# A change to a kernel

A Trainium2 kernel in raw Bass. Each change is traced through the code before it is run; then its result is given, and at the end why.

## The inputs

From the reference program:

~~~python
kernel_name = 'mk_macaron_d1_jaxref_r8_382a0a'
~~~

The reference program's inputs, by name, type and shape:

~~~text
L0_attn_x: float32 [1, 1024, 256]
L0_attn_Wq: float32 [256, 256]
L0_attn_Wk: float32 [256, 64]
L0_attn_Wv: float32 [256, 64]
L0_attn_Wo: float32 [256, 256]
L0_attn_bo: float32 [256]
L0_ffn_router_weight: float32 [8, 256]
L0_ffn_e_score_correction_bias: float32 [8]
L0_ffn_gate_w: float32 [8, 176, 256]
L0_ffn_up_w: float32 [8, 176, 256]
L0_ffn_down_w: float32 [8, 256, 176]
L0_ffn_shared_gate_w: float32 [352, 256]
L0_ffn_shared_up_w: float32 [352, 256]
L0_ffn_shared_down_w: float32 [256, 352]
~~~

## The kernel

This version passes the check below. Parts that the changes do not touch are left out, as marked.

~~~python
from contextlib import ExitStack
import concourse.bass as bass
from concourse import mybir
F32 = mybir.dt.float32
F32R = mybir.dt.float32r
BF16 = mybir.dt.bfloat16
I32 = mybir.dt.int32
ALU = mybir.AluOpType
ACT = mybir.ActivationFunctionType
AX_X = mybir.AxisListType.X
P = 128
T = 1024
TT = T // P
H = 256
HC = H // P
E = 8
NG = 4
I_MOE = 176
I_SHARED = 352
SH_BLOCKS = -(-I_SHARED // P)
RT_BLOCKS = E * I_MOE // P
BLOCKS = SH_BLOCKS + RT_BLOCKS
HALF = 512
STEPS = 2 * BLOCKS
LAST = BLOCKS - 2
GU = 4 * P
WB = GU + H
SCALE = 2.5
EPS = 1e-5
HEADS = 16
KV = 4
QG = HEADS // KV
D = 16
UNITS = TT * KV
QK_SCALE = 0.25
NEG = -1e30
GR = 2 * D
C_WQ = 0
C_WK = C_WQ + HC * QG * P
C_WV = C_WK + HC * P
C_WO = C_WV + HC * KV * D
C_RW = C_WO + QG * H
C_END = C_RW + HC * E
def macaron_kernel(nc, x_in, w_blocks, w_small, row_kind, router_bias, out_bias, out):
    with ExitStack() as ctx:
        def sb(name, shape, dt=F32, stack=ctx):
            return stack.enter_context(nc.sbuf_tensor(name, shape, dt))
        def sem(name):
            return ctx.enter_context(nc.semaphore(name))
        psum = ctx.enter_context(nc.psum_tensor("psum", [P, 8, 512], F32))
        bank = [psum[:, i, :] for i in range(8)]
# ... lines 52 to 54 left out
        wraw = sb("wraw", [P, BLOCKS, WB])
        wh = sb("wh", [P, 2, WB], F32R)
        wl = sb("wl", [P, 2, WB], F32R)
        ah = sb("ah", [P, C_RW], F32R)
        al = sb("al", [P, C_RW], F32R)
        rw = sb("rw", [P, HC, 2, E], F32R)
        ident = sb("ident", [P, P])
# ... lines 62 to 74 left out
        nt = sb("nt", [P, 2, TT])
        r8 = sb("r8", [P, 8, TT * E])
        r4 = sb("r4", [P, 4, TT * NG])
        r16 = sb("r16", [P, 2, TT * NG * NG])
        tie4 = sb("tie4", [P, NG, NG])
        tie8 = sb("tie8", [P, E, E])
        cwt = sb("cwt", [TT * E, P])
        with ExitStack() as ffn_stack:
            cwb = sb("cwb", [P, RT_BLOCKS + 1, T], F32, ffn_stack)
            act_h = sb("act_h", [P, 4, HALF], F32, ffn_stack)
            hh = sb("hh", [P, 4, HALF], F32R, ffn_stack)
            hl = sb("hl", [P, 4, HALF], F32R, ffn_stack)
        with ExitStack() as attn_stack:
            qs = sb("qs", [P, QG, T], F32R, attn_stack)
            qh = sb("qh", [P, 2, HALF], F32R, attn_stack)
# ... lines 90 to 100 left out
            prob = sb("prob", [P, 2, QG * P], F32, attn_stack)
            pall = sb("pall", [P, 2, 2, QG * P], F32R, attn_stack)
            pcur = sb("pcur", [P, 2, 2, QG * P], F32R, attn_stack)
            idle_p = sb("idle_p", [P, 4], F32, attn_stack)
            idle = sb("idle", [P, 1], F32, attn_stack)
            psums = sb("psums", [P, 2, KV, QG], F32, attn_stack)
            rsums = sb("rsums", [P, KV, QG], F32, attn_stack)
            rexp = sb("rexp", [P, QG, KV, GR], F32, attn_stack)
            rden = sb("rden", [P, QG * P], F32, attn_stack)
            att = sb("att", [P, QG * P], F32, attn_stack)
            oh = sb("oh", [P, QG * P], F32R, attn_stack)
            ol = sb("ol", [P, QG * P], F32R, attn_stack)
        wsm = cwb[:, 0:3, :].rearrange("p a b -> p (a b)")
        xn = act_h[:, :, :].rearrange("p a (b n) -> p (a b) n", n=H)
        cw_dram = nc.dram_tensor("cw_dram", (TT * E, P), F32, kind="Internal").ap()
        s_x = [sem(f"s_x{k}") for k in range(2)]
        s_w = [sem(f"s_w{k}") for k in range(3)]
        s_small = sem("s_small")
        s_router = sem("s_router")
        s_rh = sem("s_rh")
        s_rl = sem("s_rl")
        s_const = sem("s_const")
        s_pool = sem("s_pool")
        s_ah = sem("s_ah")
        s_al = sem("s_al")
        s_dve = sem("s_dve")
        s_ve = sem("s_ve")
# ... lines 128 to 133 left out
        s_lp = sem("s_lp")
        s_logit = sem("s_logit")
        s_er = sem("s_er")
        s_cw = sem("s_cw")
        s_cwt = sem("s_cwt")
        s_cwc = sem("s_cwc")
        s_cwd = sem("s_cwd")
        s_cwb = [sem(f"s_cwb{k}") for k in range(3)]
        s_ones = sem("s_ones")
        s_guh = sem("s_guh")
        s_gul = sem("s_gul")
# ... lines 145 to 150 left out
        s_h = sem("s_h")
# ... lines 152 to 181 left out
        s_rd = sem("s_rd")
        s_rexp = sem("s_rexp")
        s_rt = sem("s_rt")
        s_rden = sem("s_rden")
        s_att = sem("s_att")
        s_oh = sem("s_oh")
        s_ol = sem("s_ol")
        s_wo = sem("s_wo")
        s_x2 = sem("s_x2")
        s_out = sem("s_out")
        PAIRS = TT // 2
        block = ctx.enter_context(nc.Block())
        def block_cols(b, a, z):
            if isinstance(b, int):
                return wraw[:, b, a:z]
            return wraw[:, bass.ds(b, 1), a:z].rearrange("p a n -> p (a n)")
        def diagonal(v, k):
            return v[:, k, :].rearrange("p (g n) -> p g n", g=KV)[:, :, 0:GR]
        def expert_runs(b):
            at, runs = 0, []
            while at < P:
                e = (b * P + at) // I_MOE
                n = min(P - at, (e + 1) * I_MOE - b * P - at)
                runs.append((at, n, e))
                at += n
            return runs
        def stage_of(b):
            return (b > 0) + (b > 4)
        N_CWB = [sum(len(expert_runs(b)) for b in range(RT_BLOCKS) if stage_of(b) == k) for k in range(3)]
        @block.sync
        def _(sp):
            x_tiles = x_in.rearrange("a (t p) h -> p (a t) h", p=P)
            sp.dma_start(x[:, 0:4, :], x_tiles[:, 0:4, :]).then_inc(s_x[0], 16)
            sp.dma_start(wraw[:, 0, :], w_blocks[:, 0, :]).then_inc(s_w[0], 16)
            sp.dma_start(x[:, 4:8, :], x_tiles[:, 4:8, :]).then_inc(s_x[1], 16)
            sp.dma_start(wraw[:, 1, :], w_blocks[:, 1, :]).then_inc(s_w[1], 16)
            sp.dma_start(wsm[:, C_RW:C_END], w_small[:, C_RW:C_END]).then_inc(s_router, 16)
            sp.dma_start(kinds[:], row_kind).then_inc(s_const, 16)
            sp.dma_start(rbias[:], router_bias.partition_broadcast(P)).then_inc(s_const, 16)
            sp.dma_start(obias[:], out_bias.partition_broadcast(P)).then_inc(s_const, 16)
            sp.dma_start(wraw[:, 2:5, :], w_blocks[:, 2:5, :]).then_inc(s_w[2], 16)
            sp.dma_start(wsm[:, 0:C_RW], w_small[:, 0:C_RW]).then_inc(s_small, 16)
            for b in range(5, BLOCKS, 3):
                sp.dma_start(wraw[:, b:b + 3, :], w_blocks[:, b:b + 3, :]).then_inc(s_w[2], 16)
            def combine_weights(f):
                sp.wait_ge(s_cwc, f + 1)
                sp.dma_start(cw_dram, cwt[:]).then_inc(s_cwd, 16)
                sp.wait_ge(s_cwd, 16 * (f + 1))
                rows = cw_dram.rearrange("(e t) p -> e (t p)", e=E)
                if f == 0:
                    sp.wait_ge(s_al, 1)
                for b in range(RT_BLOCKS):
                    for at, n, e in expert_runs(b):
                        sp.dma_start(cwb[at:at + n, b + 1, :], rows[e, :].partition_broadcast(n)).then_inc(s_cwb[stage_of(b)], 16)
            def to_places(i, k, first=False):
                if not first:
                    sp.wait_ge(s_qs, 2 * QG)
                    sp.wait_ge(s_kl, 2)
                    sp.wait_ge(s_qk, 4 * i - 4)
                alone = isinstance(i, int) and i == 0
                a = P if alone else 0
                w = slice(0, P) if alone else bass.ds(i * P - P, 2 * P)
                sp.dma_start(qring[:, k, :].rearrange("p (h q) -> p h q", h=QG).bitcast(F32), qs[:, :, bass.ds(i * P, P)].bitcast(F32)).then_inc(s_ring[k], 16)
                sp.dma_start(khring[:, k, a:2 * P].bitcast(F32), kh[:, w].bitcast(F32)).then_inc(s_ring[k], 16)
                sp.dma_start(klring[:, k, a:2 * P].bitcast(F32), kl[:, w].bitcast(F32)).then_inc(s_ring[k], 16)
                if not first:
                    sp.wait_ge(s_vcl, 4)
                    sp.wait_ge(s_av, 4 * i - 4)
                for dst, src in ((vprev, vc), (vdiff, vdc)):
                    v = src[:, bass.ds(i, 1), :, :].rearrange("p a g w -> p (a g) w")
                    sp.dma_start(diagonal(dst, k).bitcast(F32), v.bitcast(F32)).then_inc(s_vr[k], 16)
            combine_weights(0)
            sp.wait_ge(s_qs, QG)
            sp.wait_ge(s_kl, 1)
            sp.wait_ge(s_vcl, 2)
            to_places(0, 0, True)
            to_places(1, 1, True)
            with sp.Fori(1, TT // 2) as j:
                for k in range(2):
                    to_places(2 * j + k, k)
            combine_weights(1)
            out_tiles = out.rearrange("a (t p) h -> p (a t) h", p=P)
            for b in range(PAIRS):
                sp.wait_ge(s_fin, PAIRS + b + 1)
                sp.dma_start(out_tiles[:, 2 * b:2 * b + 2, :], x[:, 2 * b:2 * b + 2, :]).then_inc(s_out, 16)
            sp.wait_ge(s_out, 16 * PAIRS)
        @block.gpsimd
        def _(pool):
            pool.memset(ident[:], 0.0).then_inc(s_pool, 1)
            pool.memset(zeros[:], 0.0)
            pool.memset(negs[:, 0:P], 1.0 / 32)
# ... lines 273 to 275 left out
            pool.wait_ge(s_pool, 3)
            pool.affine_select(out=ident[:], in_=ident[:], compare_op=ALU.not_equal, fill=1.0, base=0,
                               pattern=[[-1, P]], channel_multiplier=1).then_inc(s_pool, 1)
            pool.affine_select(out=tie4[:], in_=tie4[:], compare_op=ALU.is_gt, fill=0.0, base=0,
# ... lines 280 to 288 left out
            def low_gate_up(b, r, n):
                pool.wait_ge(s_guh, n)
                pool.tensor_tensor(wl[:, r, 0:GU], block_cols(b, 0, GU), wh[:, r, 0:GU].bitcast(F32),
                                   ALU.subtract).then_inc(s_gul, 1)
            def low_down(b, r, n):
                pool.wait_ge(s_dwh, n)
                pool.tensor_tensor(wl[:, r, GU:WB], block_cols(b, GU, WB), wh[:, r, GU:WB].bitcast(F32),
                                   ALU.subtract).then_inc(s_dwl, 1)
            def first_low_parts(f):
                for b in range(2):
                    low_gate_up(b, b, BLOCKS * f + b + 1)
                    low_down(b, b, BLOCKS * f + b + 1)
            def low_parts(f):
                n = BLOCKS * f + 1
                low_gate_up(2, 0, n + 2)
                with pool.Fori(1, LAST // 2) as j:
                    for k in range(2):
                        low_gate_up(2 * j + k + 1, 1 - k, n + 2 * j + k + 1)
                        low_down(2 * j + k, k, n + 2 * j + k)
                low_gate_up(LAST + 1, 1, n + LAST + 1)
                low_down(LAST, 0, n + LAST)
                low_down(LAST + 1, 1, n + LAST + 1)
            first_low_parts(0)
            pool.wait_ge(s_rh, 1)
            pool.tensor_tensor(rw[:, :, 1, :], wsm[:, C_RW:C_END].rearrange("p (c e) -> p c e", c=HC),
                               rw[:, :, 0, :].bitcast(F32), ALU.subtract).then_inc(s_rl, 1)
            pool.wait_ge(s_ah, 1)
            pool.tensor_tensor(al[:], wsm[:, 0:C_RW], ah[:].bitcast(F32), ALU.subtract).then_inc(s_al, 1)
            pool.wait_ge(s_al, 1)
            pool.memset(cwb[:, 0, :], 1.0).then_inc(s_ones, 1)
            low_parts(0)
            pool.memset(vf[:, 0, :, :], 0.0)
            pool.memset(vc[:, 0, :, :].bitcast(F32), 0.0).then_inc(s_vz, 1)
            pool.wait_ge(s_vz, 1)
            for h in range(2):
                a, z = h * TT // 2, (h + 1) * TT // 2
                pool.wait_ge(s_v, h + 1)
                pool.tensor_tensor(vd[:, a:z], vf[:, a + 1:z + 1, :, :], vf[:, a:z, :, :], ALU.subtract).then_inc(s_vd, 1)
                pool.wait_ge(s_vch, 2 * h + 1)
                pool.tensor_tensor(vc[:, a + 1:z + 1, :, D:GR], vf[:, a + 1:z + 1, :, :],
                                   vc[:, a + 1:z + 1, :, 0:D].bitcast(F32), ALU.subtract).then_inc(s_vcl, 1)
                pool.wait_ge(s_vch, 2 * h + 2)
                pool.tensor_tensor(vdc[:, a:z, :, D:GR], vd[:, a:z], vdc[:, a:z, :, 0:D].bitcast(F32),
                                   ALU.subtract).then_inc(s_vcl, 1)
            first_low_parts(1)
            pool.wait_ge(s_const, 48)
            def own_tile(j, k, first=False):
                u, s = 8 * j + k, k % 2
                if not (first and k < 2):
                    pool.wait_ge(s_av, u - 1)
                pool.wait_ge(s_pal, u + 1)
                pool.tensor_tensor(idle_p[:, k % 4:k % 4 + 1], kinds[:, 0:1], kinds[:, 1:2], ALU.add)
                pool.affine_select(out=pcur[:, s, :, :].rearrange("p w (h q) -> p (w h) q", h=QG),
                                   in_=pall[:, s, :, :].rearrange("p w (h q) -> p (w h) q", h=QG),
                                   compare_op=ALU.is_ge, fill=0.0, base=0,
                                   pattern=[[0, 2 * QG], [1, P]], channel_multiplier=-1).then_inc(s_pm, 1)
            def heads_low(i):
                pool.wait_ge(s_oh, i + 1)
                if not (isinstance(i, int) and i == 0):
                    pool.wait_ge(s_wo, i)
                pool.tensor_tensor(ol[:], att[:], oh[:].bitcast(F32), ALU.subtract).then_inc(s_ol, 1)
                xs = x[:, i, :] if isinstance(i, int) else x[:, bass.ds(i, 1), :].rearrange("p a n -> p (a n)")
                pool.tensor_tensor(xs, xs, obias[:], ALU.add).then_inc(s_xb, 1)
            def unit_pair(j, first=False):
                for k in range(8):
                    if k == 6:
                        heads_low(2 * j)
                    if k == 2 and not first:
                        heads_low(2 * j - 1)
                    own_tile(j, k, first)
            unit_pair(0, True)
            with pool.Fori(1, TT // 2) as j:
                unit_pair(j)
            heads_low(TT - 1)
            low_parts(1)
        @block.scalar
        def _(act):
            def prep(p):
                act.preload_act_table_set("natural_log_exp_and_others")
                for h in range(2):
                    ts = slice(h * TT // 2, (h + 1) * TT // 2)
                    act.wait_ge(s_ve, 2 * p + h + 1)
                    act.activation(lnv[:, ts], ve[:, ts], ACT.Ln).then_inc(s_ln, 1)
                    act.wait_ge(s_ln, 4 * p + 2 * h + 1)
                    act.activation(rs[:, ts], lnv[:, ts], ACT.Exp, scale=-0.5).then_inc(s_ln, 1)
                    for b in (2 * h, 2 * h + 1):
                        act.wait_ge(s_xt, PAIRS * p + b + 1)
                        act.activation(xh[:, :, 2 * P * b:2 * P * (b + 1)],
                                       bank[b].rearrange("p (c n) -> p c n", c=HC), ACT.Copy).then_inc(s_xh, 1)
            def high_gate_up(b, r, last):
                if last is not None:
                    act.wait_ge(s_u, last + 1)
                act.activation(wh[:, r, 0:GU], block_cols(b, 0, GU), ACT.Copy).then_inc(s_guh, 1)
            def high_down(b, r, last):
                if last is not None:
                    act.wait_ge(s_down, last + 1)
                act.activation(wh[:, r, GU:WB], block_cols(b, GU, WB), ACT.Copy).then_inc(s_dwh, 1)
            def half_step(f, j, k, first=False, last=False):
                s = STEPS * f + 4 * j + k
                act.wait_ge(s_g, s + 1)
                if not first:
                    act.wait_ge(s_hl, s - 3)
                act.activation(act_h[:, k, :], bank[4 + 2 * (k % 2)], ACT.Silu).then_inc(s_silu, 1)
                if first:
                    if k == 3:
                        high_gate_up(2, 0, s - 1)
                elif last:
                    if k == 0:
                        high_gate_up(LAST + 1, 1, s - 1)
                elif k % 2 == 0:
                    high_gate_up(2 * j + k // 2 + 1, (k // 2 + 1) % 2, s - 1)
                act.wait_ge(s_h, s + 1)
                if not first:
                    act.wait_ge(s_down, s - 3)
                act.activation(hh[:, k, :], act_h[:, k, :], ACT.Copy).then_inc(s_hh, 1)
                if last:
                    if k < 2:
                        high_down(LAST + k, k, s - 2)
                elif k % 2 == 0 and not first:
                    high_down(2 * j + k // 2, k // 2, s - 2)
            def first_blocks(f, b):
                if f == 0:
                    act.wait_ge(s_w[b], 16)
                high_gate_up(b, b, STEPS * f - 2 + b if f else None)
                high_down(b, b, STEPS * f - 2 + b if f else None)
            def ffn(f):
                half_step(f, 0, 0, first=True)
                half_step(f, 0, 1, first=True)
                act.wait_ge(s_logit, f + 1)
                act.activation(r8[:, 0, :], r8[:, 1, :], ACT.Exp, scale=-1.0).then_inc(s_er, 1)
                if f == 0:
                    act.wait_ge(s_small, 16)
                    act.activation(ah[:], wsm[:, 0:C_RW], ACT.Copy).then_inc(s_ah, 1)
                    act.wait_ge(s_w[2], 16 * 4)
                half_step(f, 0, 2, first=True)
                half_step(f, 0, 3, first=True)
                act.wait_ge(s_cwt, f + 1)
                act.activation(cwt[:], bank[3][0:TT * E, 0:P], ACT.Copy).then_inc(s_cwc, 1)
                with act.Fori(1, LAST // 2) as j:
                    for k in range(4):
                        half_step(f, j, k)
                for k in range(4):
                    half_step(f, LAST // 2, k, last=True)
            act.preload_act_table_set("natural_log_exp_and_others")
            first_blocks(0, 0)
            prep(0)
            first_blocks(0, 1)
            act.wait_ge(s_router, 16)
            act.activation(rw[:, :, 0, :], wsm[:, C_RW:C_END].rearrange("p (c e) -> p c e", c=HC), ACT.Copy).then_inc(s_rh, 1)
            ffn(0)
            prep(1)
            for h in range(2):
                a, z = h * TT // 2, (h + 1) * TT // 2
                act.wait_ge(s_kp, h + 1)
                act.activation(kh[:, HALF * h:HALF * (h + 1)], bank[4], ACT.Copy).then_inc(s_kh, 1)
                act.wait_ge(s_v, h + 1)
                act.activation(vc[:, a + 1:z + 1, :, 0:D], vf[:, a + 1:z + 1, :, :], ACT.Copy).then_inc(s_vch, 1)
                act.wait_ge(s_vd, h + 1)
                act.activation(vdc[:, a:z, :, 0:D], vd[:, a:z], ACT.Copy).then_inc(s_vch, 1)
                for g in range(QG):
                    n = QG * h + g
# ... lines 450 to 452 left out
                    b = bank[5 + g % 2]
                    act.activation(qh[:, n % 2, :], b, ACT.Copy, scale=QK_SCALE)
                    act.activation(qb[:, n % 2, :], b, ACT.Copy, scale=kinds[:, 0:1]).then_inc(s_qb, 1)
            for b in range(2):
                first_blocks(1, b)
            def unit(j, k, first=False):
                u = 8 * j + k
# ... lines 460 to 476 left out
            def probs_high(u, s, first):
                act.wait_ge(s_pt, u + 1)
                if not first:
                    act.wait_ge(s_av, u - 1)
                act.activation(pall[:, s, 0, :], bank[4], ACT.Copy).then_inc(s_pah, 1)
            def inverse_sums(i):
                act.wait_ge(s_rt, i + 1)
                if not (isinstance(i, int) and i == 0):
                    act.wait_ge(s_att, i)
                act.activation(rden[:], bank[7], ACT.Copy).then_inc(s_rden, 1)
            def heads_high(i):
                act.wait_ge(s_att, i + 1)
                if not (isinstance(i, int) and i == 0):
                    act.wait_ge(s_wo, i)
                act.activation(oh[:], att[:], ACT.Copy).then_inc(s_oh, 1)
            for k in range(8):
                unit(0, k, True)
# ... lines 494 to 502 left out
        def _(pe):
            def prep(p, h):
                if p == 0:
                    pe.wait_ge(s_pool, 6)
                for b in (2 * h, 2 * h + 1):
                    pe.wait_ge(s_xn, PAIRS * p + b + 1)
                    for c in range(HC):
                        for t in range(2):
                            at = (2 * c + t) * P
                            i = pe.transpose(bank[b][:, at:at + P], xn[:, 2 * b + t, c * P:(c + 1) * P], ident[:])
                    i.then_inc(s_xt, 1)
            def product(dst, left, right, n_left=None, first=True):
                pairs = [(0, 0), (0, 1), (1, 0)]
                chunks = len(left[0])
                for c in range(chunks):
                    for n, (a, b) in enumerate(pairs):
                        i = pe.matmul(dst, left[a][c], right[b][c], start=first and c == 0 and n == 0,
                                      stop=c == chunks - 1 and n == 2, skip_group_check=not first)
                return i
            def cols(w, at, n):
                return [w[:, at + c * n:at + (c + 1) * n] for c in range(HC)]
            def gate_up(f, j, k, t, r, first=False):
                s = STEPS * f + 4 * j + k
                if first:
                    pe.wait_ge(s_xl, PAIRS * 2 * f + 2 * t + 2)
                pe.wait_ge(s_gul, BLOCKS * f + 2 * j + r + 1)
                if not (first and k < 2):
                    pe.wait_ge(s_h, s - 1)
                for n, sm in ((0, s_g), (1, s_u)):
                    left = [[w[:, r, (2 * n + c) * P:(2 * n + c + 1) * P] for c in range(HC)] for w in (wh, wl)]
                    right = [[v[:, c, HALF * t:HALF * (t + 1)] for c in range(HC)] for v in (xh, xl)]
                    product(bank[4 + 2 * (k % 2) + n], left, right).then_inc(sm, 1)
            def down(f, j, k, t, r):
                pe.wait_ge(s_dwl, BLOCKS * f + 2 * j + r + 1)
                pe.wait_ge(s_hl, STEPS * f + 4 * j + k + 1)
                for tt in range(4):
                    tile_ = 4 * t + tt
                    dst = bank[tile_ // 2][:, (tile_ % 2) * H:(tile_ % 2 + 1) * H]
                    left = [[v[:, k, tt * P:(tt + 1) * P]] for v in (hh, hl)]
                    right = [[w[:, r, GU:WB]] for w in (wh, wl)]
                    i = product(dst, left, right, first=False)
                i.then_inc(s_down, 1)
            def open_sums(banks):
                for b in banks:
                    pe.matmul(bank[b], zeros[:, 0:P], zeros[:], start=True, stop=False, skip_group_check=True)
            def logits():
                for t in range(TT):
                    for n in range(2 * HC):
                        v, c = (xh, xl)[n // HC], n % HC
                        i = pe.matmul(bank[3][:, t * 2 * E:(t + 1) * 2 * E], v[:, c, t * P:(t + 1) * P],
                                      rw[:, c, :, :].rearrange("p a e -> p (a e)"), start=n == 0, stop=n == 2 * HC - 1)
                i.then_inc(s_lp, 1)
            def ffn(f):
                gate_up(f, 0, 0, 0, 0, True)
                gate_up(f, 0, 1, 0, 1, True)
                if f == 0:
                    pe.wait_ge(s_rl, 1)
                pe.wait_ge(s_xl, PAIRS * (2 * f + 1))
                logits()
                open_sums((0, 1))
                down(f, 0, 0, 0, 0)
                gate_up(f, 0, 2, 1, 0, True)
                down(f, 0, 1, 0, 1)
                gate_up(f, 0, 3, 1, 1, True)
                pe.wait_ge(s_cw, f + 1)
                pe.transpose(bank[3][0:TT * E, 0:P], r8[:, 6, :], ident[:]).then_inc(s_cwt, 1)
                pe.wait_ge(s_cwc, f + 1)
                open_sums((2, 3))
                gate_up(f, 1, 0, 0, 0)
                down(f, 0, 2, 1, 0)
                gate_up(f, 1, 1, 1, 0)
                down(f, 0, 3, 1, 1)
                def rest_of_pair(j):
                    gate_up(f, j, 2, 0, 1)
                    down(f, j, 0, 0, 0)
                    gate_up(f, j, 3, 1, 1)
                    down(f, j, 1, 1, 0)
                with pe.Fori(1, LAST // 2 - 1) as j:
                    rest_of_pair(j)
                    gate_up(f, j + 1, 0, 0, 0)
                    down(f, j, 2, 0, 1)
                    gate_up(f, j + 1, 1, 1, 0)
                    down(f, j, 3, 1, 1)
                z = LAST // 2
                rest_of_pair(z - 1)
                gate_up(f, z, 0, 0, 0)
                down(f, z - 1, 2, 0, 1)
                gate_up(f, z, 1, 0, 1)
                down(f, z - 1, 3, 1, 1)
                gate_up(f, z, 2, 1, 0)
                down(f, z, 0, 0, 0)
                down(f, z, 1, 0, 1)
                gate_up(f, z, 3, 1, 1)
                down(f, z, 2, 1, 0)
                down(f, z, 3, 1, 1)
            parts = lambda at, n: [cols(w, at, n) for w in (ah, al)]
            xs = lambda a, z: [[v[:, c, a:z] for c in range(HC)] for v in (xh, xl)]
            prep(0, 0)
            prep(0, 1)
            ffn(0)
            prep(1, 0)
            prep(1, 1)
            for h in range(2):
                pe.wait_ge(s_xl, PAIRS + 2 * h + 2)
                if h:
                    pe.wait_ge(s_kl, h)
                product(bank[4], parts(C_WK, P), xs(HALF * h, HALF * (h + 1))).then_inc(s_kp, 1)
                if h:
                    pe.wait_ge(s_v, h)
                for t in range(TT // 2):
                    at = HALF * h + t * P
                    i = product(bank[7][:, t * KV * D:(t + 1) * KV * D], xs(at, at + P), parts(C_WV, KV * D))
                i.then_inc(s_vp, 1)
                for g in range(QG):
                    n = QG * h + g
                    if n >= 2:
                        pe.wait_ge(s_qb, n - 1)
                    left = [[w[:, C_WQ + (c * QG + g) * P:C_WQ + (c * QG + g + 1) * P] for c in range(HC)] for w in (ah, al)]
                    product(bank[5 + g % 2], left, xs(HALF * h, HALF * (h + 1))).then_inc(s_qp, 1)
            def scores(j, k, first):
# ... lines 623 to 625 left out
                if not (first and k < 2):
                    pe.wait_ge(s_exp, u - 1)
                rows = slice(32 * g, 32 * (g + 1))
                for h in range(QG):
                    q = qring[rows, r, h * P:(h + 1) * P]
                    lo = (h % 2) * 2 * P
                    b = bank[2 * s + h // 2]
                    if first and r == 0:
                        pe.matmul(b[:, lo:lo + P], negs[rows, 0:P], negs[rows, P:2 * P], start=True, stop=True)
                        a, z = P, 2 * P
                    else:
# ... lines 637 to 640 left out
            def turn(u, s, first=False):
                pe.wait_ge(s_exp, u + 1)
                if not first:
                    pe.wait_ge(s_pal, u)
                for h in range(QG):
                    i = pe.transpose(bank[4][:, h * P:(h + 1) * P], prob[:, s, h * P:(h + 1) * P], ident[:])
                i.then_inc(s_pt, 1)
# ... lines 648 to 661 left out
            def turn_sums(i):
                pe.wait_ge(s_rexp, i + 1)
                if not (isinstance(i, int) and i == 0):
                    pe.wait_ge(s_rden, i)
                for h in range(QG):
                    m = pe.transpose(bank[7][:, h * P:(h + 1) * P], rexp[:, h, :, :].rearrange("p g r -> p (g r)"), ident[:])
                m.then_inc(s_rt, 1)
            def project(i):
                pe.wait_ge(s_ol, i + 1)
                if not (isinstance(i, int) and i == 0):
                    pe.wait_ge(s_x2, i)
                left = [[v[:, h * P:(h + 1) * P] for h in range(QG)] for v in (oh, ol)]
                right = [[w[:, C_WO + h * H:C_WO + (h + 1) * H] for h in range(QG)] for w in (ah, al)]
                product(bank[5][:, 0:H], left, right).then_inc(s_wo, 1)
            def step(j, k, first=False):
                if k in (5, 1) and not (first and k == 1):
                    turn_sums(2 * j + (0 if k == 5 else -1))
                scores(j, k, first)
                if not (first and k == 0):
                    turn(8 * j + k - 1, (k + 1) % 2, first and k == 1)
                if not (first and k < 2):
                    values(j + (k - 2) // 8, (k - 2) % 4, k % 2, ((k - 2) // 4) % 2, first and k < 6)
                if k in (0, 4) and not (first):
                    project(2 * j + (-1 if k == 4 else -2))
            pe.wait_ge(s_qb, 2 * QG)
            for k in range(8):
                step(0, k, True)
            with pe.Fori(1, TT // 2) as j:
                for k in range(8):
                    step(j, k)
            turn(UNITS - 1, 1)
            values(TT // 2 - 1, 2, 0, 1)
            project(TT - 2)
            values(TT // 2 - 1, 3, 1, 1)
            turn_sums(TT - 1)
            project(TT - 1)
            prep(2, 0)
            prep(2, 1)
            ffn(1)
        @block.vector
        def _(dve):
            links = [0]
            def link(i):
                links[0] += 1
                i.then_inc(s_dve, 1)
                dve.wait_ge(s_dve, links[0])
            def stats(p, h):
                tiles = range(h * TT // 2, (h + 1) * TT // 2)
                ts = slice(tiles[0], tiles[-1] + 1)
                for t in tiles:
                    i = dve.bn_stats(bst[:, t, :], x[:, t, :])
                link(i)
                for t in tiles:
                    i = dve.bn_aggr(mv[:, t, :], bst[:, t, :])
                link(i)
                dve.tensor_scalar(ve[:, ts], mv[:, ts, 1], EPS, None, ALU.add).then_inc(s_ve, 1)
            def norm(p, h):
                tiles = range(h * TT // 2, (h + 1) * TT // 2)
                ts = slice(tiles[0], tiles[-1] + 1)
                dve.wait_ge(s_ln, 4 * p + 2 * h + 2)
                link(dve.tensor_tensor(nt[:, 0, ts], ve[:, ts], rs[:, ts], ALU.mult))
                link(dve.tensor_tensor(nt[:, 1, ts], nt[:, 0, ts], rs[:, ts], ALU.mult))
                link(dve.tensor_scalar(nt[:, 0, ts], nt[:, 1, ts], -0.5, 1.5, ALU.mult, ALU.add))
                link(dve.tensor_tensor(rs[:, ts], rs[:, ts], nt[:, 0, ts], ALU.mult))
                for b in (2 * h, 2 * h + 1):
                    for t in (2 * b, 2 * b + 1):
                        i = dve.tensor_scalar(xn[:, t, :], x[:, t, :], mv[:, t, 0:1], rs[:, t:t + 1],
                                              ALU.subtract, ALU.mult)
                    i.then_inc(s_xn, 1)
            def lows(p, h):
                for b in (2 * h, 2 * h + 1):
                    dve.wait_ge(s_xh, PAIRS * p + b + 1)
                    cs = slice(2 * P * b, 2 * P * (b + 1))
                    dve.tensor_tensor(xl[:, :, cs], bank[b].rearrange("p (c n) -> p c n", c=HC),
                                      xh[:, :, cs].bitcast(F32), ALU.subtract).then_inc(s_xl, 1)
            def route_scores(f):
                dve.wait_ge(s_lp, f + 1)
                lg = bank[3][:, 0:2 * TT * E].rearrange("p (t a e) -> p t a e", a=2, e=E)
                link(dve.tensor_copy(v3(r8[:, 0, :], E), lg[:, :, 0, :]))
                dve.tensor_tensor(v3(r8[:, 1, :], E), lg[:, :, 1, :], v3(r8[:, 0, :], E), ALU.add).then_inc(s_logit, 1)
            def rank(vals, n, tie, above, equal, dst):
                a = vals.unsqueeze(3).to_broadcast([P, TT, n, n])
                b = vals.unsqueeze(2).to_broadcast([P, TT, n, n])
                v4 = lambda ap: ap.rearrange("p (t i j) -> p t i j", i=n, j=n)
                dve.tensor_tensor(v4(above), b, a, ALU.is_gt)
                link(dve.tensor_tensor(v4(equal), b, a, ALU.is_equal))
                q = equal.rearrange("p (t m) -> p t m", t=TT)
                link(dve.tensor_tensor(q, q, tie[:].rearrange("p i j -> p (i j)").unsqueeze(1).to_broadcast([P, TT, n * n]), ALU.mult))
                link(dve.tensor_tensor(above, above, equal, ALU.add))
                link(dve.tensor_reduce(dst, above.rearrange("p (m j) -> p m j", j=n), AX_X, ALU.add))
# ... lines 752 to 767 left out
            def route_experts(f):
                big = cwb[:, 3, :].rearrange("p (a n) -> p a n", a=2)
                rank(v3(r8[:, 4, :], E), E, tie8, big[:, 0, :], big[:, 1, :], r8[:, 5, :])
                link(dve.tensor_scalar(r8[:, 5, :], r8[:, 5, :], 2.0, None, ALU.is_lt))
                link(dve.tensor_tensor(r8[:, 5, :], r8[:, 5, :], r8[:, 2, :], ALU.mult))
                link(dve.tensor_reduce(r4[:, 3, 0:TT], v3(r8[:, 5, :], E), AX_X, ALU.add))
                link(dve.tensor_scalar(r4[:, 3, 0:TT], r4[:, 3, 0:TT], 1e-20, None, ALU.add))
                link(dve.reciprocal(r4[:, 3, TT:2 * TT], r4[:, 3, 0:TT]))
                link(dve.tensor_scalar(r4[:, 3, TT:2 * TT], r4[:, 3, TT:2 * TT], SCALE, None, ALU.mult))
                cw = r8[:, 6, :].rearrange("p (e t) -> p t e", e=E)
                dve.tensor_tensor(cw, v3(r8[:, 5, :], E), r4[:, 3, TT:2 * TT].unsqueeze(2).to_broadcast([P, TT, E]),
                                  ALU.mult).then_inc(s_cw, 1)
            def half_step(f, j, k, row=None):
                s = STEPS * f + 4 * j + k
                h = act_h[:, k, :]
                dve.wait_ge(s_silu, s + 1)
                if row is not None:
                    n = s + 1 - 4 * (f + 1)
                    dve.tensor_tensor(h, h, row, ALU.mult).then_inc(s_cwm, 1)
                    dve.wait_ge(s_cwm, n)
                dve.wait_ge(s_u, s + 1)
                dve.tensor_tensor(h, bank[5 + 2 * (k % 2)], h, ALU.mult).then_inc(s_h, 1)
                dve.wait_ge(s_hh, s + 1)
                dve.tensor_tensor(hl[:, k, :], h, hh[:, k, :].bitcast(F32), ALU.subtract).then_inc(s_hl, 1)
            def finish(f, h):
                dve.wait_ge(s_down, STEPS * (f + 1) - 2 + 2 * h)
                for b in (2 * h, 2 * h + 1):
                    xs = x[:, 2 * b:2 * b + 2, :].rearrange("p t h -> p (t h)")
                    i = dve.scalar_tensor_tensor(out=xs, in0=bank[b], scalar=0.5, in1=xs, op0=ALU.mult, op1=ALU.add)
                    i.then_inc(s_fin, 1)
            def ffn(f):
                def row_of(b, t):
                    if isinstance(b, int):
                        b = max(b - SH_BLOCKS + 1, 0)
                        return cwb[:, b, HALF * t:HALF * (t + 1)]
                    return cwb[:, bass.ds(b - SH_BLOCKS + 1, 1), HALF * t:HALF * (t + 1)].rearrange("p a n -> p (a n)")
                def pair(j):
                    for k in range(4):
                        half_step(f, j, k, row_of(2 * j + k // 2, k % 2))
                half_step(f, 0, 0)
                half_step(f, 0, 1)
                route_scores(f)
                route_groups(f)
                half_step(f, 0, 2)
                route_experts(f)
                half_step(f, 0, 3)
                dve.wait_ge(s_ones, f + 1)
                half_step(f, 1, 0, row_of(2, 0))
                half_step(f, 1, 1, row_of(2, 1))
                dve.wait_ge(s_cwb[0], 16 * N_CWB[0] * (f + 1))
                half_step(f, 1, 2, row_of(3, 0))
                half_step(f, 1, 3, row_of(3, 1))
                dve.wait_ge(s_cwb[1], 16 * N_CWB[1] * (f + 1))
                with dve.Fori(2, 4) as j:
                    pair(j)
                dve.wait_ge(s_cwb[2], 16 * N_CWB[2] * (f + 1))
                with dve.Fori(4, LAST // 2) as j:
                    pair(j)
                z = LAST // 2
                half_step(f, z, 0, row_of(LAST, 0))
                half_step(f, z, 1, row_of(LAST + 1, 0))
                half_step(f, z, 2, row_of(LAST, 1))
                finish(f, 0)
                half_step(f, z, 3, row_of(LAST + 1, 1))
                if f == 0:
                    dve.wait_ge(s_fin, PAIRS * f + 2)
                    stats(1, 0)
                    norm(1, 0)
                finish(f, 1)
                dve.wait_ge(s_fin, PAIRS * (f + 1))
            for h in range(2):
                dve.wait_ge(s_x[h], 16)
                stats(0, h)
            for h in range(2):
                norm(0, h)
                lows(0, h)
            ffn(0)
            stats(1, 1)
            lows(1, 0)
            norm(1, 1)
            lows(1, 1)
            for h in range(2):
                cs = slice(HALF * h, HALF * (h + 1))
                dve.wait_ge(s_kh, h + 1)
                dve.tensor_tensor(kl[:, cs], bank[4], kh[:, cs].bitcast(F32), ALU.subtract).then_inc(s_kl, 1)
                dve.wait_ge(s_vp, h + 1)
                dve.tensor_copy(vf[:, 1 + h * TT // 2:1 + (h + 1) * TT // 2, :, :],
                                bank[7][:, 0:TT // 2 * KV * D].rearrange("p (t g d) -> p t g d", t=TT // 2, g=KV)).then_inc(s_v, 1)
# ... lines 856 to 860 left out
            def pick_max(j, k):
                u, s = 8 * j + k, k % 2
                dve.wait_ge(s_qk, u + 1)
                dve.memset(idle[:], 0.0)
                v = psum[:, 2 * s:2 * s + 2, :].rearrange("p b (h w k) -> p (b h) w k", h=2, w=2)
                dve.copy_predicated(v[:, :, 0, :], sel_q[:].bitcast(I32), v[:, :, 1, :]).then_inc(s_sel, 1)
                dve.wait_ge(s_sel, u + 1)
                dve.tensor_reduce(nmax[:, s, :], v[:, :, 0, :], AX_X, ALU.max, negate=True).then_inc(s_nm, 1)
            def probs_low(u, s):
                dve.wait_ge(s_pah, u + 1)
                dve.tensor_tensor(pall[:, s, 1, :], bank[4], pall[:, s, 0, :].bitcast(F32), ALU.subtract).then_inc(s_pal, 1)
            def invert_sums(i, k):
                dve.wait_ge(s_exp, 4 * i + 4)
                dve.reciprocal(rsums[:], psums[:, k, :, :]).then_inc(s_rd, 1)
                if not (isinstance(i, int) and i == 0):
                    dve.wait_ge(s_rt, i)
                dve.wait_ge(s_rd, i + 1)
                dve.tensor_copy(rexp[:], rsums[:].rearrange("p g h -> p h g").unsqueeze(3).to_broadcast([P, QG, KV, GR]))\
                   .then_inc(s_rexp, 1)
            def normalise(i):
                dve.wait_ge(s_av, 4 * i + 4)
                if not (isinstance(i, int) and i == 0):
                    dve.wait_ge(s_ol, i)
                dve.wait_ge(s_rden, i + 1)
                dve.tensor_tensor(att[:], bank[6], rden[:], ALU.mult).then_inc(s_att, 1)
            def add_heads(i):
                dve.wait_ge(s_wo, i + 1)
                dve.wait_ge(s_xb, i + 1)
                xs = x[:, i, :] if isinstance(i, int) else x[:, bass.ds(i, 1), :].rearrange("p a n -> p (a n)")
                dve.tensor_tensor(xs, bank[5][:, 0:H], xs, ALU.add).then_inc(s_x2, 1)
# ... lines 891 to 905 left out
            for k in range(8):
                step(0, k, True)
            with dve.Fori(1, TT // 2) as j:
                for k in range(8):
                    step(j, k)
            probs_low(UNITS - 1, 1)
            invert_sums(TT - 1, 1)
            add_heads(TT - 2)
            normalise(TT - 1)
            add_heads(TT - 1)
            dve.wait_ge(s_x2, TT)
            dve.memset(cwb[:, 0, :], 1.0).then_inc(s_ones, 1)
            for h in range(2):
                stats(2, h)
            for h in range(2):
                norm(2, h)
                lows(2, h)
            ffn(1)
def _lay_out(np, a):
    def hidden_rows(shared, routed):
        pad = np.zeros((SH_BLOCKS * P - I_SHARED, H), np.float32)
        rows = np.concatenate([shared, pad, routed.reshape(E * I_MOE, H)])
        return rows.reshape(BLOCKS, P, H)
    gate = hidden_rows(a["L0_ffn_shared_gate_w"], a["L0_ffn_gate_w"]).reshape(BLOCKS, P, HC, P)
    up = hidden_rows(a["L0_ffn_shared_up_w"], a["L0_ffn_up_w"]).reshape(BLOCKS, P, HC, P)
    down = hidden_rows(a["L0_ffn_shared_down_w"].T, a["L0_ffn_down_w"].transpose(0, 2, 1))
    to_cols = lambda w: w.transpose(3, 0, 2, 1).reshape(P, BLOCKS, HC * P)
    blocks = np.concatenate([to_cols(gate), to_cols(up), down.transpose(1, 0, 2)], axis=2)
    wq = a["L0_attn_Wq"].reshape(HC, P, KV, QG, 1, D)
    wq = np.concatenate([wq, wq], axis=4).transpose(1, 0, 3, 2, 4, 5).reshape(P, HC * QG * P)
    wk = a["L0_attn_Wk"].reshape(HC, P, KV, 1, D)
    wk = np.concatenate([wk, wk], axis=3).transpose(1, 0, 2, 3, 4).reshape(P, HC * P)
    wv = a["L0_attn_Wv"].reshape(HC, P, KV * D).transpose(1, 0, 2).reshape(P, HC * KV * D)
    wo = a["L0_attn_Wo"].reshape(KV, QG, 1, D, H)
    wo = np.concatenate([wo, wo], axis=2).transpose(0, 2, 3, 1, 4).reshape(P, QG * H)
    rw = a["L0_ffn_router_weight"].T.reshape(HC, P, E).transpose(1, 0, 2).reshape(P, HC * E)
    small = np.concatenate([wq, wk, wv, wo, rw], axis=1)
    kinds = np.zeros((P // (2 * D), 2, D, 2), np.float32)
    kinds[:, 0, :, 1] = 1.0
    kinds[:, 1, :, 0] = QK_SCALE
    kinds[:, 1, :, 1] = -1.0
    return {
        "x_in": a["L0_attn_x"], "w_blocks": blocks, "w_small": small, "row_kind": kinds.reshape(P, 2),
        "router_bias": a["L0_ffn_e_score_correction_bias"], "out_bias": a["L0_attn_bo"],
    }
def kernel(**inputs):
    import numpy as np
    import concourse.bacc as bacc
    from concourse import mybir as _mybir
    from concourse.bass_utils import run_bass_kernel_spmd as run
    nc = bacc.Bacc("TRN2", target_bir_lowering=False, num_devices=1)
    arrays = {k: np.ascontiguousarray(v) for k, v in _lay_out(np, {k: np.asarray(v) for k, v in inputs.items()}).items()}
    args = [nc.dram_tensor(k, v.shape, _mybir.dt.from_np(v.dtype), kind="ExternalInput").ap() for k, v in arrays.items()]
    out = nc.dram_tensor("out_dram", (1, T, H), F32, kind="ExternalOutput").ap()
    macaron_kernel(nc, *args, out)
    return run(nc, [arrays], core_ids=[0]).results[0]["out_dram"]
~~~

## The check

Each version is built for the chip and then run in the instruction-level simulator with its race detector on. The run must end, and the outputs must be finite and agree with the reference within bounds. A version can fail by a data race, a semaphore race, a deadlock, NaN or inf, wrong values, a read of memory that it has not written, or a refusal by the build. The simulator fills memory that was never written with NaN and refuses most reads of bytes that still belong to an earlier tile. The race detector takes semaphore waits and drains, with what follows from them, as order. Queue order serves between TensorE's matmuls and transposes, except in the row-tile case below; on another engine it does not order a compute instruction's write after an earlier compute instruction's read, whatever the distance. It also counts as data races, when nothing orders them, two engines on one PSUM bank and 32-partition quadrant, reads included; two matmuls from different row tiles of one tiling mode into one bank and quadrant; and two Pool instructions in which different Q7 cores both read or both write the same 16 partitions, the cores being counted from each operand's start partition. A wait on an engine's compute instruction covers its earlier compute instructions. Most reads of SBUF or PSUM bytes last written under another tensor's name are refused, padding included.

## Change 1, to the kernel above

~~~diff
--- before.py
+++ after.py
@@ -110,7 +110,7 @@
             att = sb("att", [P, QG * P], F32, attn_stack)
             oh = sb("oh", [P, QG * P], F32R, attn_stack)
             ol = sb("ol", [P, QG * P], F32R, attn_stack)
-        wsm = cwb[:, 0:3, :].rearrange("p a b -> p (a b)")
+        wsm = cwb[:, RT_BLOCKS - 2:RT_BLOCKS + 1, :].rearrange("p a b -> p (a b)")
         xn = act_h[:, :, :].rearrange("p a (b n) -> p (a b) n", n=H)
         cw_dram = nc.dram_tensor("cw_dram", (TT * E, P), F32, kind="Internal").ap()
         s_x = [sem(f"s_x{k}") for k in range(2)]
@@ -191,6 +191,8 @@
         s_out = sem("s_out")
         PAIRS = TT // 2
         block = ctx.enter_context(nc.Block())
+        def small_part(k):
+            return slice(k * C_RW // 3, (k + 1) * C_RW // 3)
         def block_cols(b, a, z):
             if isinstance(b, int):
                 return wraw[:, b, a:z]
@@ -219,18 +221,17 @@
             sp.dma_start(kinds[:], row_kind).then_inc(s_const, 16)
             sp.dma_start(rbias[:], router_bias.partition_broadcast(P)).then_inc(s_const, 16)
             sp.dma_start(obias[:], out_bias.partition_broadcast(P)).then_inc(s_const, 16)
-            sp.dma_start(wraw[:, 2:5, :], w_blocks[:, 2:5, :]).then_inc(s_w[2], 16)
             sp.dma_start(wsm[:, 0:C_RW], w_small[:, 0:C_RW]).then_inc(s_small, 16)
-            for b in range(5, BLOCKS, 3):
+            for b in range(2, BLOCKS, 3):
                 sp.dma_start(wraw[:, b:b + 3, :], w_blocks[:, b:b + 3, :]).then_inc(s_w[2], 16)
             def combine_weights(f):
                 sp.wait_ge(s_cwc, f + 1)
                 sp.dma_start(cw_dram, cwt[:]).then_inc(s_cwd, 16)
                 sp.wait_ge(s_cwd, 16 * (f + 1))
                 rows = cw_dram.rearrange("(e t) p -> e (t p)", e=E)
-                if f == 0:
-                    sp.wait_ge(s_al, 1)
                 for b in range(RT_BLOCKS):
+                    if f == 0 and b == RT_BLOCKS - 3:
+                        sp.wait_ge(s_al, 3)
                     for at, n, e in expert_runs(b):
                         sp.dma_start(cwb[at:at + n, b + 1, :], rows[e, :].partition_broadcast(n)).then_inc(s_cwb[stage_of(b)], 16)
             def to_places(i, k, first=False):
@@ -308,14 +309,15 @@
                 low_gate_up(LAST + 1, 1, n + LAST + 1)
                 low_down(LAST, 0, n + LAST)
                 low_down(LAST + 1, 1, n + LAST + 1)
+            pool.memset(cwb[:, 0, :], 1.0).then_inc(s_ones, 1)
             first_low_parts(0)
             pool.wait_ge(s_rh, 1)
             pool.tensor_tensor(rw[:, :, 1, :], wsm[:, C_RW:C_END].rearrange("p (c e) -> p c e", c=HC),
                                rw[:, :, 0, :].bitcast(F32), ALU.subtract).then_inc(s_rl, 1)
-            pool.wait_ge(s_ah, 1)
-            pool.tensor_tensor(al[:], wsm[:, 0:C_RW], ah[:].bitcast(F32), ALU.subtract).then_inc(s_al, 1)
-            pool.wait_ge(s_al, 1)
-            pool.memset(cwb[:, 0, :], 1.0).then_inc(s_ones, 1)
+            for k in range(3):
+                pool.wait_ge(s_ah, k + 1)
+                w = small_part(k)
+                pool.tensor_tensor(al[:, w], wsm[:, w], ah[:, w].bitcast(F32), ALU.subtract).then_inc(s_al, 1)
             low_parts(0)
             pool.memset(vf[:, 0, :, :], 0.0)
             pool.memset(vc[:, 0, :, :].bitcast(F32), 0.0).then_inc(s_vz, 1)
@@ -364,13 +366,16 @@
         @block.scalar
         def _(act):
             def prep(p):
-                act.preload_act_table_set("natural_log_exp_and_others")
+                if p:
+                    act.preload_act_table_set("natural_log_exp_and_others")
                 for h in range(2):
                     ts = slice(h * TT // 2, (h + 1) * TT // 2)
                     act.wait_ge(s_ve, 2 * p + h + 1)
                     act.activation(lnv[:, ts], ve[:, ts], ACT.Ln).then_inc(s_ln, 1)
                     act.wait_ge(s_ln, 4 * p + 2 * h + 1)
                     act.activation(rs[:, ts], lnv[:, ts], ACT.Exp, scale=-0.5).then_inc(s_ln, 1)
+                    if p == 0 and h == 0:
+                        first_blocks(0, 0)
                     for b in (2 * h, 2 * h + 1):
                         act.wait_ge(s_xt, PAIRS * p + b + 1)
                         act.activation(xh[:, :, 2 * P * b:2 * P * (b + 1)],
@@ -412,25 +417,33 @@
                 high_gate_up(b, b, STEPS * f - 2 + b if f else None)
                 high_down(b, b, STEPS * f - 2 + b if f else None)
             def ffn(f):
+                def split_small(k):
+                    if f == 0:
+                        act.activation(ah[:, small_part(k)], wsm[:, small_part(k)], ACT.Copy).then_inc(s_ah, 1)
+                if f == 0:
+                    act.wait_ge(s_small, 16)
                 half_step(f, 0, 0, first=True)
+                split_small(0)
                 half_step(f, 0, 1, first=True)
+                split_small(1)
                 act.wait_ge(s_logit, f + 1)
                 act.activation(r8[:, 0, :], r8[:, 1, :], ACT.Exp, scale=-1.0).then_inc(s_er, 1)
+                half_step(f, 0, 2, first=True)
+                split_small(2)
                 if f == 0:
-                    act.wait_ge(s_small, 16)
-                    act.activation(ah[:], wsm[:, 0:C_RW], ACT.Copy).then_inc(s_ah, 1)
                     act.wait_ge(s_w[2], 16 * 4)
-                half_step(f, 0, 2, first=True)
                 half_step(f, 0, 3, first=True)
+                half_step(f, 1, 0)
                 act.wait_ge(s_cwt, f + 1)
-                act.activation(cwt[:], bank[3][0:TT * E, 0:P], ACT.Copy).then_inc(s_cwc, 1)
-                with act.Fori(1, LAST // 2) as j:
+                act.activation(cwt[:], bank[7][0:TT * E, 0:P], ACT.Copy).then_inc(s_cwc, 1)
+                for k in range(1, 4):
+                    half_step(f, 1, k)
+                with act.Fori(2, LAST // 2) as j:
                     for k in range(4):
                         half_step(f, j, k)
                 for k in range(4):
                     half_step(f, LAST // 2, k, last=True)
             act.preload_act_table_set("natural_log_exp_and_others")
-            first_blocks(0, 0)
             prep(0)
             first_blocks(0, 1)
             act.wait_ge(s_router, 16)
@@ -554,6 +567,7 @@
                 i.then_inc(s_lp, 1)
             def ffn(f):
                 gate_up(f, 0, 0, 0, 0, True)
+                prep(2 * f, 1)
                 gate_up(f, 0, 1, 0, 1, True)
                 if f == 0:
                     pe.wait_ge(s_rl, 1)
@@ -564,12 +578,13 @@
                 gate_up(f, 0, 2, 1, 0, True)
                 down(f, 0, 1, 0, 1)
                 gate_up(f, 0, 3, 1, 1, True)
-                pe.wait_ge(s_cw, f + 1)
-                pe.transpose(bank[3][0:TT * E, 0:P], r8[:, 6, :], ident[:]).then_inc(s_cwt, 1)
-                pe.wait_ge(s_cwc, f + 1)
                 open_sums((2, 3))
                 gate_up(f, 1, 0, 0, 0)
                 down(f, 0, 2, 1, 0)
+                pe.wait_ge(s_h, STEPS * f + 4)
+                pe.wait_ge(s_cw, f + 1)
+                pe.transpose(bank[7][0:TT * E, 0:P], r8[:, 6, :], ident[:]).then_inc(s_cwt, 1)
+                pe.wait_ge(s_cwc, f + 1)
                 gate_up(f, 1, 1, 1, 0)
                 down(f, 0, 3, 1, 1)
                 def rest_of_pair(j):
@@ -598,7 +613,6 @@
             parts = lambda at, n: [cols(w, at, n) for w in (ah, al)]
             xs = lambda a, z: [[v[:, c, a:z] for c in range(HC)] for v in (xh, xl)]
             prep(0, 0)
-            prep(0, 1)
             ffn(0)
             prep(1, 0)
             prep(1, 1)
@@ -696,7 +710,6 @@
             turn_sums(TT - 1)
             project(TT - 1)
             prep(2, 0)
-            prep(2, 1)
             ffn(1)
         @block.vector
         def _(dve):
@@ -835,12 +848,14 @@
                     norm(1, 0)
                 finish(f, 1)
                 dve.wait_ge(s_fin, PAIRS * (f + 1))
-            for h in range(2):
-                dve.wait_ge(s_x[h], 16)
-                stats(0, h)
-            for h in range(2):
-                norm(0, h)
-                lows(0, h)
+            dve.wait_ge(s_x[0], 16)
+            stats(0, 0)
+            norm(0, 0)
+            dve.wait_ge(s_x[1], 16)
+            stats(0, 1)
+            lows(0, 0)
+            norm(0, 1)
+            lows(0, 1)
             ffn(0)
             stats(1, 1)
             lows(1, 0)
@@ -915,11 +930,12 @@
             add_heads(TT - 1)
             dve.wait_ge(s_x2, TT)
             dve.memset(cwb[:, 0, :], 1.0).then_inc(s_ones, 1)
-            for h in range(2):
-                stats(2, h)
-            for h in range(2):
-                norm(2, h)
-                lows(2, h)
+            stats(2, 0)
+            norm(2, 0)
+            stats(2, 1)
+            lows(2, 0)
+            norm(2, 1)
+            lows(2, 1)
             ffn(1)
 def _lay_out(np, a):
     def hidden_rows(shared, routed):
~~~

### Trace

1. Hunks in order.
- `wsm` moves from `cwb` rows 0..2 to rows 9..11 (RT_BLOCKS is 11, so `cwb` has 12 rows).
- `small_part(k)` is new and cuts C_RW columns in three.
- SP: the weight loads become one loop, `w_small` goes before them, and the `s_al` wait moves to b == 8 with value 3.
- Pool: the `s_ones` memset goes first, and `al` is made in three parts.
- ACT: the preload in `prep` is only for p > 0, `first_blocks(0, 0)` moves inside `prep(0)`, `ah` is made in three parts, and `half_step(f, 1, 0)` precedes the `cwt` copy, which now reads bank 7.
- PE: `prep(2 * f, 1)` moves into `ffn` after the first `gate_up`. The `cw` transpose moves from bank 3 to bank 7 and later, and its waits on `s_cw` and `s_cwc` leave the place before `open_sums((2, 3))`.
- DVE: `stats`, `norm` and `lows` are interleaved by half, for p = 0 and p = 2.

2. `wsm` size. C_WK = 1024, C_WV = 1280, C_WO = 1408, C_RW = 2432, C_END = 2448; three rows hold 3072 columns. The parts are 0..810, 810..1621, 1621..2432, which cover C_RW without a gap. The router columns lie in row 11.

3. Does a combine-weight DMA overwrite `wsm` early? `cwb[at:at + n, b + 1, :]` reaches row 9 at b = 8, where `sp.wait_ge(s_al, 3)` stands. Each Pool subtract follows `pool.wait_ge(s_ah, k + 1)`, so ACT's reads are covered. The router reads come earlier on Pool and ACT and are tied by `s_rh`, so `s_al` at 3 covers them as well. Rows 1..8 no longer hold small weights. Row 3 is DVE scratch in `route_experts`, ended before `s_cw`, which leads through `s_cwt` and `s_cwc` to SP.

4. `s_ones`. Row 0 is free of `wsm` now, SP writes only rows 1 and up, and DVE waits `s_ones` before reading row 0. The early memset has no conflict.

5. Weight load counts. `range(2, 14, 3)` gives 2, 5, 8, 11: four DMAs, matching `act.wait_ge(s_w[2], 16 * 4)`. That wait stands before `half_step(f, 0, 3)`, whose k == 3 branch first reads block 2.

6. Start-up order, asked as a deadlock question. DVE: `stats(0, 0)` raises `s_ve` to 1; ACT does Ln and Exp, `s_ln` = 2; DVE `norm(0, 0)` raises `s_xn` to 2. PE `prep(0, 0)` raises `s_xt` to 2. ACT, after `first_blocks(0, 0)`, raises `s_xh` to 2. DVE `stats(0, 1)` then `lows(0, 0)` raise `s_xl` to 2. PE `gate_up(0, 0, ...)` needs `s_xl` 2 and `s_gul` 1; the latter comes from Pool after `s_guh` 1. Then PE `prep(0, 1)` needs `s_xn` 4, given by `norm(0, 1)` after `s_ln` 4, which ACT gives after `s_ve` 2. ACT finishes `s_xh` 4, then `first_blocks(0, 1)`. No cycle arises.

7. Does ACT's Silu overwrite `xn` too soon? `xn` tiles 0..3 are `act_h` rows 0 and 1, tiles 4..7 rows 2 and 3. `half_step(f, 0, 0)` waits `s_g`, issued after `prep(0, 0)`; k = 2 waits for a `gate_up` after `prep(0, 1)`. For f = 1, `gate_up` needs `s_xl` 10, met by `lows(2, 0)`. Closed by `act.wait_ge(s_g, s + 1)`.

8. `al` in front of PE. The attention projections read `al`. Pool issues the subtracts before `low_parts(0)`, and PE's `gate_up(0, 1, 0, ...)` waits `s_gul` 3, which comes after them on Pool. The wait covers the earlier writes.

9. Bank 7 for the `cw` transpose. Its previous reader is DVE `half_step(f, 0, 3)` on `bank[5 + 2]`, with `s_h` 4 for f = 0; `pe.wait_ge(s_h, STEPS * f + 4)` covers it. The next write is `gate_up(f, 1, 1, ...)`, after `s_cwc`. ACT reaches the copy after `half_step(f, 1, 0)`, which needs `s_g` 5, `s_h` 5 and, for `high_down(2, 0, 2)`, `s_down` 3. PE issues `gate_up(1, 0)` and `down(0, 2)` before the transpose, and DVE's fifth half step uses row 0 of `cwb` only. No cycle here either.

10. What did the removed waits before `open_sums((2, 3))` protect? Bank 3 holds the logits: `logits()` writes `bank[3][:, t * 2 * E:...]` and increments `s_lp`. DVE `route_scores` reads them: `lg = bank[3][:, 0:2 * TT * E]`, first with `dve.tensor_copy`, then with the add that increments `s_logit`. Before the change PE waited `s_cw`, which DVE raises after `route_scores`, and so ordered the reads before any new write to bank 3.

11. The PE waits now between `logits()` and `open_sums((2, 3))`, f = 0:
- `down(0, 0)`: `s_dwl` 1, `s_hl` 1.
- `gate_up(0, 2, 1, 0, True)`: `s_xl` 4, `s_gul` 1, `s_h` 1.
- `down(0, 1)`: `s_dwl` 2, `s_hl` 2.
- `gate_up(0, 3, 1, 1, True)`: `s_xl` 4, `s_gul` 2, `s_h` 2.

The strongest DVE fact is `s_hl` 2, raised at the end of DVE `half_step(f, 0, 1)`. The DVE program is `half_step(f, 0, 1)`, then `route_scores(f)`, so the reads of bank 3 come after that increment.

12. Could another engine carry the order? The Pool counts 1 and 2 come from `first_low_parts`, which depends on ACT's `first_blocks`, not on `s_logit`. PE waits on no ACT semaphore in this stretch. `route_groups` is left out, but it is DVE work after the reads and cannot make PE wait. The new waits on `s_h` 4 and `s_cw` come after `open_sums` and after `gate_up(f, 1, 0, ...)`. That `gate_up` waits `s_h` 3, also too late.

13. So `pe.matmul(bank[b], zeros[:, 0:P], zeros[:], start=True, ...)` for b = 3 writes all 512 columns and all partitions of the bank while nothing orders DVE's two reads before it. The Trainium skill's PSUM page says that a TensorE write and a VectorE read of one bank and quadrant at once raise a collision, and that the hardware does not arbitrate. In time, the reads may well end during `gate_up(0, 3)`, but that is a distance, not an order. For f = 1 the counts shift by 28 or 14 and the gap is the same.

14. Bank 2 in the same call: its last readers are ACT and DVE in `prep` and `lows`, covered by `s_xl` 4 before `logits()`. Only bank 3 is exposed.

15. Weighing. The moved `wsm`, the split `ah` and `al`, the start order and the bank 7 transpose all close on a printed wait. The write of bank 3 against the reads in `route_scores` is unordered on every schedule, so the race detector is expected to report it already in the first FFN. Wrong logits would only follow if the timing were bad. The forecast is a data race on PSUM bank 3.

Verdict before the run: it fails with a data race (chance of passing: 4 in 100).

### Result

The version failed with a data race.

~~~text
PsumBankConflict: PSUM bank conflict (core 0): PE WRITE(psum) and the earlier DVE READ(psum) both use PSUM bank 3, partitions 0-31, and nothing orders them: the earlier instruction is DVE instruction #44 and engine PE is only synchronized with DVE instructions through #42.
Prior Instruction I-2961 : DVE TensorTensor wait:S[s_dve]>=13 out=[dt.float32@r8_set+64:[[512, 128], [1, 64]]] in=[dt.float32@psum_set+1544:[[4096, 128], [16, 8], [1, 8]], dt.float32@r8_set:[[512, 128], [1, 64]]] op=AluOpType.add  update:S[s_logit]++1
Current Instruction I-1311 :  PE Matmult out=[dt.float32@psum_set+1536:[[4096, 128], [1, 512]]] in=[dt.bfloat16@zeros_set:[[512, 128], [1, 512]], dt.bfloat16@zeros_set:[[512, 128], [1, 128]]] start_tensor_calc=True stop_tensor_calc=False tile_size=(128, 128) tile_position=(0, 0) 
~~~

## Trying a fix

Steps 10 to 13 found this fault. The message's PE Matmult is the bank 3 write of `open_sums((2, 3))`; DVE instruction #44, raising `s_logit`, is the second read in `route_scores`, while PE knows DVE only through #42. A repair must restore that order before the write.

~~~diff
--- before.py
+++ after.py
@@ -579,4 +579,5 @@
                 down(f, 0, 1, 0, 1)
                 gate_up(f, 0, 3, 1, 1, True)
+                pe.wait_ge(s_logit, f + 1)
                 open_sums((2, 3))
                 gate_up(f, 1, 0, 0, 0)
~~~

`s_logit` at f + 1 completes the add and covers the earlier copy, so both reads of bank 3 precede the write in each FFN. No cycle arises: DVE needs `s_lp`, raised before this wait, and its first two half steps need no later PE work. The next increment needs the next FFN's logits, so the count is safe. The late `s_cw` wait and bank 7 stay. A fault hidden in a left-out line remains possible. Chance of passing: 90 in 100.

The patched version passed the check.

The run confirms that the wait on `s_logit` orders both reads before bank 3 is opened, and that no second fault shows; the patched version was not run on a chip. The patch cures the fault. It holds back only `open_sums((2, 3))` for `route_scores`: `gate_up(f, 1, 0, 0, 0)` waits for `s_h` at STEPS * f + 3 in any case, which DVE raises in `half_step(f, 0, 2)`, after `route_scores`. By the same wait, `open_sums((2, 3))` could instead stand between that `gate_up` and `down(f, 0, 2, 1, 0)` with no wait on `s_logit`; no run tested that.

## Why change 1 failed

The deciding rule is the check's bank rule: two engines on one PSUM bank and 32-partition quadrant need an order. Before the change, `s_cw` gave it, since `route_experts` raises it after `route_scores` on DVE. A chip would be harmed if the two overlap, with a collision error and wrong logits, or if the zeros land first; the timing is not run.

The trace in hindsight. The forecast was right, for the right cause. Steps 10 to 13 decided it: step 10 found what the removed `s_cw` wait ordered, and step 11 found the newest DVE fact that PE holds.

Step 13 has a false count: "For f = 1 the counts shift by 28 or 14". The `s_xl` counts shift by 8, from 4 to 12, since PAIRS is 4. The gap it claims for f = 1 still follows from the code.

Step 13's remark that the reads "may well end during `gate_up(0, 3)`" is a guess and not run. Step 12 mentions the left-out `route_groups` without resting on it.

The patched version keeps the new start order, the moved `wsm` and the bank 7 transpose, so the check accepts those closings.

To carry over. When a wait is moved later together with its instruction, list every access that the wait also ordered: here `s_cw` guarded the bank 3 reads in `route_scores` against `open_sums((2, 3))`, besides feeding the transpose.
